# A change to a kernel

A Trainium2 kernel in raw Bass. Each change is traced through the code before it is run; then its result is given, and at the end why.

## The inputs

From the reference program:

~~~python
kernel_name = 'mk_cond_resid_d4_seqx_r4_9c0c0f'
~~~

The reference program's inputs, by name, type and shape:

~~~text
x: float32 [32, 64, 512]
itok_B_1_198: int32 [32]
itok_B_0_3: int32 [32]
itok_B_0_6: int32 [32]
itok_Bx257_0_4111: int32 [32, 257]
itok_B_37_3939: int32 [32]
L0_cond_weights: float32 [200, 64, 64]
L1_cond_W_base: float32 [512, 512]
L1_cond_Wt: float32 [512, 512]
L1_cond_A: float32 [4, 16, 512]
L1_cond_B_w: float32 [4, 512, 16]
L1_cond_Wp: float32 [512, 512]
L1_cond_scaling: float32 [4]
L2_cond_W: float32 [512, 512]
L2_cond_A: float32 [8, 16, 512]
L2_cond_Bm: float32 [8, 512, 16]
L2_cond_scalings: float32 [8]
L3_cond_Wq: float32 [512, 512]
L3_cond_Wk: float32 [256, 512]
L3_cond_Wv: float32 [256, 512]
L3_cond_Wo: float32 [512, 512]
L3_cond_q_norm_scale: float32 [64]
L3_cond_k_norm_scale: float32 [64]
L3_cond_k_blocks: float32 [4112, 4, 16, 64]
L3_cond_v_blocks: float32 [4112, 4, 16, 64]
~~~

## The kernel

This version passes the check below. Parts that the changes do not touch are left out, as marked.

~~~python
from contextlib import ExitStack
import numpy as np
# ... lines 3 to 8 stand in the diff
ACT = mybir.ActivationFunctionType
AX = mybir.AxisListType
NB, T, D, HD = 32, 64, 512, 64
NPAIR = 16
NG = 4
NBLK = 257
KVROWS = 4112 * 16
RO = 4
RQ = 3
RS, RP, RT = 3, 4, 3
LT, LV, LO, LF = 3, 5, 10, 11
# ... lines 20 to 49 left out
    def done(self, ins, s, *key):
        n = 1 if s in ("pe", "act", "dve", "pool") else 16
        self.count[s] = self.count.get(s, 0) + n
        ins.then_inc(self._sem(s), n)
        assert key not in self.new, key
        self.new[key] = (s, self.count[s])
    def need(self, eng, who, *key):
        s, v = self.known.get(key, ("pe", 0)) if self.known is not None else ("pe", 0)
        if self.known and key not in self.known:
            raise KeyError(key)
        if self.seen.get((who, s), 0) < v:
            self.seen[(who, s)] = v
            eng.wait_ge(self._sem(s), v)
class Ring:
    def __init__(self, banks):
        self.banks, self.n, self.readers, self.where = banks, 0, [()] * len(banks), {}
    def take(self, need, key, readers):
        i = self.n % len(self.banks)
        self.n += 1
        for r in self.readers[i]:
            need(*r)
        self.readers[i] = readers
        self.where[key] = self.banks[i]
        return self.banks[i]
def program(nc, book, X, W0, WB, WT, AT, BT, WP, W2, A2, V2D, WQKV, WO, KV, TBL, CFD, CID, FSD, SCR, out):
    ctx = ExitStack()
    with ctx:
        book.start(nc, ctx)
        def sb(name, shape, dt=F32):
            return ctx.enter_context(nc.sbuf_tensor(name, shape, dt))
        psum = [ctx.enter_context(nc.psum_tensor(f"ps{i}", [128, 512], F32)) for i in range(8)]
# ... lines 81 to 89 left out
        def f(name, p0=0, p1=128):
            a, b = FS[name]
# ... lines 92 to 121 stand in the diff
        t2 = sb("t2", [128, 512])
# ... lines 123 to 133 stand in the diff
        rs = sb("rs", [128, 128])
# ... lines 135 to 165 stand in the diff
        kvf = small[:, 0:1]
        rf = small[:, 1:2]
# ... lines 168 to 180 left out
        ringA = Ring(psum)
        ringS = Ring(psum[0:3])
        ringT = Ring(psum[3:6])
        ringO = Ring([psum[6]])
        ringF = Ring([psum[7]])
# ... lines 186 to 189 left out
        def _(pe):
            def need(*key):
                book.need(pe, "pe", *key)
# ... lines 193 to 203 stand in the diff
                        ins = mm(ps[:, p * 128:(p + 1) * 128], xs[:, p, fc * 128:(fc + 1) * 128], w0[:, G % 2, p, :],
                                 start=True, stop=True)
                    done(ins, "x1", G, fc)
            def factors():
# ... lines 208 to 217 left out
                ps = ringA.take(need, ("v1",), [("v1c",)])
                for j in range(4):
                    ins = mm(ps[0:64, :], bt[:, j, :], wp[:, j, :], start=(j == 0), stop=(j == 3))
# ... lines 221 to 249 stand in the diff
                ps = ringT.take(need, ("qt", p), [("qtc", p)])
                for gp in range(2):
# ... lines 252 to 271 left out
            def index_kill():
                need("CA")
                need("CB")
                need("vA")
                need("vB")
                ps = ringA.take(need, ("kill",), [("VA",), ("VB",)])
                mm(ps[:, 0:16], CA[:, 0:128], vA, start=True, stop=False)
                mm(ps[:, 0:16], CB[:, 0:128], vB, start=False, stop=True)
                mm(ps[0:32, 16:32], CA[:, 128:160], vA, start=True, stop=False)
                ins = mm(ps[0:32, 16:32], CB[:, 128:160], vB, start=False, stop=True)
                done(ins, "kill")
            def index_win():
# ... lines 284 to 286 left out
                for i in range(21):
                    mm(ps[0:32, i * 16:(i + 1) * 16], MA[:, i * 32:(i + 1) * 32], VA, start=True, stop=False)
                    ins = mm(ps[0:32, i * 16:(i + 1) * 16], MB[:, i * 32:(i + 1) * 32], VB[:, :], start=False, stop=True)
                done(ins, "win")
# ... lines 291 to 330 stand in the diff
                    need("old", b, c_)
                    need("patch", b, c_)
                need("new", p)
                for gp in range(2):
                    ps = ringT.take(need, ("kt", b, gp), [("ktc", b, gp)])
                    for c_ in range(2):
                        tr(ps[:, c_ * 128:(c_ + 1) * 128], KVo[:, p % RO, h * 2 + c_, gp * 128:(gp + 1) * 128], ident)
                    hs = slice(h * 64, h * 64 + 64)
                    ins = tr(ps[:, 256:320], KVn[hs, p % 4, gp * 128:(gp + 1) * 128], c("ident", h * 64, h * 64 + 64)[:, hs])
                    done(ins, "kt", b, gp)
            def scores(n):
                b, g = HEADS[n]
                p, h, gp, g2 = b // 2, b % 2, g // 2, g % 2
# ... lines 344 to 351 stand in the diff
                need("exp", n)
                ps = ringT.take(need, ("pt", n), [("ptc", n)])
# ... lines 354 to 372 left out
            def turn_out(b):
                need("oc", b)
                ps = ringT.take(need, ("ot", b), [("otc", b)])
                for gp in range(2):
# ... lines 377 to 383 stand in the diff
                       start=(k == 0), stop=False, skip_group_check=True)
# ... lines 385 to 402 stand in the diff
                if n % 8 == 0 and 2 <= n // 8 + 1 < NPAIR:
                    qt(n // 8 + 1)
                if n % 4 == 1 and n // 4 + 1 < NB:
# ... lines 406 to 417 left out
        def _(act):
            def need(*key):
                book.need(act, "act", *key)
            def done(ins, *key):
# ... lines 422 to 450 stand in the diff
                        need("ld", "n", p - 2)
                    done(nc.scalar.copy(nt[:, p % 2, 256:512], ringA.where[("kv", p)][:, 256:512]), "kvv", p)
# ... lines 453 to 457 left out
            def qsquare(p):
                need("q", p)
# ... lines 460 to 466 stand in the diff
            def qtc(p):
                need("qt", p)
                need("qzero")
                if p >= RQ:
# ... lines 471 to 497 stand in the diff
                    need("sp", n)
                    need("pzero")
                    if n >= RP:
# ... lines 501 to 504 left out
                if 0 <= m < 128 and m % 2 == 0:
                    need("pt", m)
# ... lines 507 to 512 stand in the diff
                    if p >= 2:
                        need("ld", "out", p - 2)
                    done(nc.scalar.copy(Fo[:, p % 2, :], ringF.where[("f", p)][:, :]), "fc", p)
        @block.vector
        def _(dve):
            def need(*key):
                book.need(dve, "dve", *key)
            def done(ins, *key):
# ... lines 521 to 526 stand in the diff
            need("ld", "ci")
            done(v.tensor_scalar(w0i[:, :], cint("cond"), 64, None, ALU.mult), "w0i0")
            step(v.tensor_scalar(ti[:, 0:1], cint("kvw"), 4, None, ALU.arith_shift_right), "ti0")
            done(v.tensor_scalar(ti[:, 1:2], cint("kvw"), 15, None, ALU.bitwise_and), "ti1")
            done(v.tensor_tensor(w0i[:, :], w0i[:, :], cint("c").to_broadcast([128, 16]), ALU.add), "w0i")
# ... lines 532 to 538 stand in the diff
            step(v.tensor_copy(rf, ti[:, 1:2]), "rf")
            step(v.tensor_scalar(oh, c("iota16", 0, 32), rf[0:32, :], None, ALU.is_equal), "oh")
# ... lines 541 to 544 left out
            def blockdiag(G):
                need("ld", "stage", G)
                if G >= 2:
                    need("x1", G - 2, 3)
# ... lines 549 to 555 stand in the diff
            ang = t1[:, :].rearrange("p (a d) -> p a d", a=16)
            kvt = small[:, 2:18]
            kvg = t2[:, 0:16]
# ... lines 559 to 564 left out
            for i, (dst, off) in enumerate(((sq[:, :], 0.0), (yy[:, :], 0.25))):
# ... lines 566 to 570 left out
                step(v.scalar_tensor_tensor(dst, n_, -C3, m_, ALU.mult, ALU.add), "rr", i, 5)
                if off:
                    step(v.tensor_scalar(dst, dst, float(np.pi / 2), None, ALU.add), "rr", i, 6)
# ... lines 574 to 586 stand in the diff
                                        c("iota16", 0, 32).unsqueeze(1).to_broadcast([32, 21, 16]), ALU.mult, ALU.add), "r336")
            done(v.tensor_tensor(E, blkf.unsqueeze(2).to_broadcast([32, 21, 32]),
                                 c("ident", 0, 32)[:, 0:32].unsqueeze(1).to_broadcast([32, 21, 32]), ALU.mult), "E")
            step(v.tensor_scalar(rows, r336[:, 0:256], oh[:, 0:1], None, ALU.mult), "rows", 0)
# ... lines 591 to 620 stand in the diff
                done(v.tensor_copy(bwB, ringA.where[("bw",)][0:32, 8:9]), "bwc")
                need("bwc")
                book.new[("bwd",)] = book.new[("bwc",)]
                a, b_ = ringA.where[("spA",)], ringA.where[("spB",)]
# ... lines 625 to 630 left out
            def survive():
                need("kill")
                ps = ringA.where[("kill",)]
                for nm, P, o, t_, v_, g_, V in (("A", 128, 0, tA, vA, gA, VA), ("B", 32, 16, tB, vB, gB, VB[:, :])):
                    step(v.tensor_scalar(t_, ps[0:P, o:o + 16], 0.0, None, ALU.is_equal), "alive", nm)
                    step(v.tensor_tensor(t_, t_, v_, ALU.mult), "alive2", nm)
                    done(v.tensor_tensor(V, t_, g_, ALU.mult), "V" + nm)
            def winners():
                need("win")
                step(v.tensor_copy(w336, ringA.where[("win",)][0:32, 0:336]), "w336")
                step(v.tensor_scalar(win, w336[:, 0:320], oh[:, 0:1], None, ALU.mult), "winner", 0)
                for k in range(1, 16):
                    w = min(320, 336 - k)
                    step(v.scalar_tensor_tensor(win[:, 0:w], w336[:, k:k + w], oh[:, k:k + 1], win[:, 0:w], ALU.mult,
                                                ALU.add), "winner", k)
# ... lines 646 to 653 stand in the diff
                done(v.tensor_copy(inw[64:128, :], pr[:, 1, :]), "inwd")
            def zc(G, s, z, mk, M):
# ... lines 656 to 681 stand in the diff
                    need(k0 + "y", p)
                    v.tensor_tensor(t1[:, 0:w].rearrange("p (h a d) -> p h a d", a=2, d=32), y,
                                    a.unsqueeze(1).to_broadcast([128, nh, 2, 32]), ALU.mult)
# ... lines 685 to 689 left out
                if 3 in parts:
                    need(k0 + "sum", p)
                    if k0 == "q" and p >= 2:
                        need("qt", p - 2)
# ... lines 694 to 760 stand in the diff
                    b = n // 4
                    need("s", n)
# ... lines 763 to 775 left out
                if 0 <= m < 128 and m % 4 == 3:
# ... lines 777 to 782 left out
                    done(v.tensor_tensor(Os[:, b % 2, :].rearrange("p (g d) -> p g d", g=4),
                                         ringO.where[("o", b)][:, 0:256].rearrange("p (g d) -> p g d", g=4),
# ... lines 785 to 797 stand in the diff
            def need(*key):
                book.need(pool, "pool", *key)
            off = bass.IndirectOffsetOnAxis
# ... lines 801 to 807 stand in the diff
                if G == 0:
                    need("ti")
# ... lines 810 to 812 left out
            def old(p):
                if p >= RO:
                    need("pv", 8 * (p - RO) + 7)
                for h in range(2):
                    for c_ in range(2):
                        b = 2 * p + h
                        ins = nc.gpsimd.indirect_dma_start(KVo[:, p % RO, h * 2 + c_, :], None, KV[:, :],
# ... lines 820 to 831 stand in the diff
                need("ld", "n", p)
# ... lines 833 to 846 left out
        def _(sp):
            def need(*key):
                book.need(sp, "sp", *key)
            def load(dst, src, *key):
                book.done(nc.sync.dma_start(dst, src), "d_" + "_".join(map(str, key)), "ld", *key)
# ... lines 852 to 855 left out
            load(xs, X[:, 0, :, :], "x", 0)
            load(wt, WT[:, :, :], "wt")
# ... lines 858 to 868 stand in the diff
                    load(xs, X[:, G + 1, :, :], "x", G + 1)
                for p in range(4 * G, 4 * G + 4):
# ... lines 871 to 878 stand in the diff
            for p in PAIRS:
                need("ld", "out", p)
# ... lines 881 to 908 left out
def _layout(i):
    a = {k: np.asarray(v) for k, v in i.items()}
    cf, cc = _constants()
    cond, i1, i2, kv = (a[k].astype(np.int32) for k in ("itok_B_1_198", "itok_B_0_3", "itok_B_0_6", "itok_B_37_3939"))
# ... lines 913 to 917 left out
        return np.repeat(v.reshape(16, 2).T, 64, axis=0)
# ... lines 919 to 938 left out
    wo = a["L3_cond_Wo"].T.reshape(2, 2, 2, 64, 512).transpose(0, 2, 1, 3, 4).reshape(512, 512)
# ... lines 940 to 981 left out
~~~

## The check

Each version is built for the chip and then run in the instruction-level simulator with its race detector on. The run must end, and the outputs must be finite and agree with the reference within bounds. A version can fail by a data race, a semaphore race, a deadlock, NaN or inf, wrong values, a read of memory that it has not written, or a refusal by the build. The simulator fills memory that was never written with NaN and refuses most reads of bytes that still belong to an earlier tile.

## Change 1, to the kernel above

~~~diff
--- before.py
+++ after.py
@@ -3,6 +3,8 @@
 import concourse.bass as bass
 from concourse import mybir
 F32 = mybir.dt.float32
+F32R = mybir.dt.float32r
+ARENA = 28160
 I32 = mybir.dt.int32
 U32 = mybir.dt.uint32
 ALU = mybir.AluOpType
@@ -92,30 +94,14 @@
             return fs[p0:p1, a:b]
         ident = c("ident")
         x3T = sb("x3T", [128, 4, 2048])
-        qT = sb("qT", [128, RQ, 2, 512])
-        tail = sb("tail", [128, 8, 512])
-        RA = sb("RA", [128, 5 * 2048])
-        wq = sb("wq", [128, 4, 1024])
-        wo = wq[:, :, 512:1024]
-        d1 = RA[:, 0:2048].rearrange("p (k n) -> p k n", k=4)
-        d2 = RA[:, 2048:4096].rearrange("p (k n) -> p k n", k=4)
-        xs = RA[:, 4096:6144].rearrange("p (k n) -> p k n", k=4)
-        x1T = RA[:, 6144:8192].rearrange("p (k n) -> p k n", k=4)
-        x2T = RA[:, 8192:10240].rearrange("p (k n) -> p k n", k=4)
-        wt = x3T[:, :, 1024:1536]
-        wp = x3T[:, :, 1536:2048]
+        sc = sb("sc", [128, 2, 512])
+        tr_ = sb("tr_", [128, 2, 2, 32])
+        KVo = sb("KVo", [128, RO, 4, 512])
         at = sb("at", [128, 4, 64])
         bt = sb("bt", [128, 4, 64])
-        v1 = sb("v1", [64, 512])
-        v2 = sb("v2", [128, 512])
-        z1 = sb("z1", [64, 512])
-        z2 = sb("z2", [128, 512])
-        stage = tail[:, 0:2, :].rearrange("p a (b n) -> p (a b) n", n=64)
         mk1 = sb("mk1", [64, 32])
         mk2 = sb("mk2", [128, 32])
         w0i = sb("w0i", [128, 16], I32)
-        qr = sb("qr", [128, 2, 512])
-        tab = {(n, h): sb(f"tab{n}{h}", [128, 16, 2, 32]) for n in "qk" for h in "ab"}
         sq = sb("sq", [128, 512])
         yy = sb("yy", [128, 512])
         t1 = sb("t1", [128, 512])
@@ -123,11 +109,6 @@
         ss = sb("ss", [128, 2, 8])
         gg = sb("gg", [128, 4, 2, 32])
         nt = sb("nt", [128, 2, 512])
-        KVo = sb("KVo", [128, RO, 4, 512])
-        lastKV = KVo[:, RO - 1, :, :].rearrange("p a n -> p (a n)")
-        w0 = lastKV[:, 0:1024].rearrange("p (a b n) -> p a b n", a=2, b=4)
-        u1 = lastKV[:, 1024:1280].rearrange("p (k n) -> p k n", k=4)
-        u2 = lastKV[:, 1280:1792].rearrange("p (k n) -> p k n", k=4)
         thr = sb("thr", [128, 32])
         nmx = sb("nmx", [128, 128])
         sm = sb("sm", [128, 128])
@@ -135,31 +116,67 @@
         io = sb("io", [128, 2, 32], U32)
         iw = sb("iw", [128, 2, 32], U32)
         inw = sb("inw", [128, 16], U32)
-        at_ = [0]
-        def ra(n, pattern, **k):
-            at_[0] += n
-            return RA[:, at_[0] - n:at_[0]].rearrange(pattern, **k)
-        ks = ra(1280, "p (r g n) -> p r g n", r=2, g=2)
-        Sp = ra(320 * RS, "p (r n) -> p r n", r=RS)
-        Pp = ra(384 * RP, "p (r n) -> p r n", r=RP)
-        PT = ra(384 * RT, "p (r n) -> p r n", r=RT)
-        Os = ra(512, "p (r n) -> p r n", r=2)
-        oT = ra(1024, "p (r g h n) -> p r g h n", r=2, g=2, h=2)
-        Fo = ra(1024, "p (r n) -> p r n", r=2)
-        mask = ra(640, "p (r n) -> p r n", r=2)
-        KVn = ra(2048, "p (r n) -> p r n", r=4)
-        tmp = tail[:, 2:8, :].rearrange("p a n -> p (a n)")
+        base = nc.sbuf_base
+        sb("arena", [128, ARENA])
+        def place(name, at_, shape, dt=F32):
+            n = int(np.prod(shape[1:]))
+            assert at_ + n <= ARENA, name
+            return nc.alloc_sbuf_tensor_at(name, shape, dt, offset=base + 4 * at_)
+        def halves(name, at_, shape):
+            n = int(np.prod(shape[1:]))
+            return place(name + "h", at_, shape, F32R), place(name + "l", at_ + n, shape, F32R)
+        d1 = halves("d1", 0, [128, 4, 512])
+        d2 = halves("d2", 4096, [128, 4, 512])
+        x2T = halves("x2T", 8192, [128, 4, 512])
+        x13 = halves("x13", 12288, [128, 4, 512])
+        wkv = halves("wkv", 16384, [128, 4, 512])
+        u1 = halves("u1", 20480, [128, 4, 64])
+        u2 = halves("u2", 20992, [128, 4, 128])
+        v1 = halves("v1", 22016, [64, 512])
+        v2 = halves("v2", 23040, [128, 512])
+        z1 = halves("z1", 24064, [64, 512])
+        z2 = halves("z2", 25088, [128, 512])
+        wq = place("wq", 26112, [128, 4, 512])
+        qTd = halves("qT", 0, [128, RQ, 2, 512])
+        qr = place("qr", 6144, [128, 2, 512])
+        wor = place("wor", 7168, [128, 2, 512])
+        ksd = halves("ks", 8192, [128, 2, 2, 320])
+        Sp = place("Sp", 10752, [128, RS, 320])
+        Pp = place("Pp", 11712, [128, RP, 384])
+        PT = place("PT", 13248, [128, RT, 384])
+        Os = place("Os", 14400, [128, 2, 256])
+        oTd = halves("oT", 14912, [128, 2, 2, 2, 128])
+        Fo = place("Fo", 16960, [128, 2, 512])
+        mask = place("mask", 17984, [128, 2, 320])
+        KVn = place("KVn", 18624, [128, 4, 512])
+        wo = halves("wo", 20672, [128, 4, 512])
+        def slot(i):
+            return KVo[:, i, :, :]
+        xs = x3T[:, :, 1536:2048]
+        wt = x3T[:, :, 1024:1536]
+        wp = slot(0)
+        wkr = slot(0)
+        d1r = slot(1)
+        d2r = slot(2)
+        last = slot(3).rearrange("p a n -> p (a n)")
+        w0 = last[:, 0:1024].rearrange("p (a b n) -> p a b n", a=2, b=4)
+        u2r = last[:, 1024:1536].rearrange("p (k n) -> p k n", k=4)
+        v2r = last[:, 1536:2048]
+        def stage(G):
+            return x3T[:, G // 2, 512 + (G % 2) * 256:768 + (G % 2) * 256].rearrange("p (a n) -> p a n", n=64)
+        tmp = slot(1).rearrange("p a n -> p (a n)")
+        tmq = slot(2).rearrange("p a n -> p (a n)")
         E = tmp[0:32, 0:672].rearrange("p (i b) -> p i b", b=32)
-        MA = tmp[:, 672:1344]
-        MB = tmp[0:32, 1344:2016]
-        CA = tmp[:, 2016:2176]
-        CB = tmp[0:32, 2176:2336]
-        r336 = tmp[0:32, 2336:2672]
-        w336 = tmp[0:32, 2672:3008]
-        idx = x3T[:, 1, 512:1024]
+        r336 = tmp[0:32, 672:1008]
+        w336 = tmp[0:32, 1008:1344]
+        CA = tmp[:, 1344:1504]
+        CB = tmp[0:32, 1504:1664]
+        MA = tmq[:, 0:672]
+        MB = tmq[0:32, 672:1344]
+        idx = x3T[:, 3, 512:1024]
         rows = idx[0:32, 0:256]
-        win = tail[0:32, 1, 0:320]
-        wine = tail[0:32, 0, 0:320]
+        win = x3T[0:32, 2, 512:832]
+        wine = x3T[0:32, 3, 512:832]
         small = sb("small", [128, 160])
         ti = sb("ti", [128, 24], I32)
         blk = sb("blk", [32, 21], I32)
@@ -193,11 +210,16 @@
             def done(ins, *key):
                 book.done(ins, "pe", *key)
             mm, tr = nc.tensor.matmul, nc.tensor.transpose
+            def three(ps, w, x, start, stop):
+                mm(ps, w[1], x[0], start=start, stop=False)
+                mm(ps, w[0], x[1], start=False, stop=False)
+                return mm(ps, w[0], x[0], start=False, stop=stop)
+            def part(t, *ix):
+                return tuple(a[ix] for a in t)
+            ALL = slice(None)
             def layer0(G):
                 need("ld", "x", G)
                 need("w0", G)
-                if G >= 1:
-                    need("x2", G - 1, 3)
                 for fc in range(4):
                     ps = ringA.take(need, ("x1", G, fc), [("x1c", G, fc)])
                     for p in range(4):
@@ -221,29 +243,33 @@
                 done(ins, "v1")
             def low(G, s, src, dense, u, z, v, M):
                 pre = ("x1c", "x2c")[s - 1]
+                R = slice(0, M)
                 ps = ringA.take(need, (f"z{s}", G), [(f"z{s}c", G)])
                 for k in range(4):
                     need(pre, G, k)
-                    ins = mm(ps[0:M, :], u[:, k, :], src[:, k, :], start=(k == 0), stop=(k == 3))
+                    ins = three(ps[0:M, :], part(u, ALL, k, ALL), part(src, ALL, k, ALL), k == 0, k == 3)
                 done(ins, f"z{s}", G)
                 for o in range(4):
-                    ps = ringA.take(need, (f"x{s + 1}", G, o), [(f"x{s + 1}c", G, o)])
+                    C = slice(o * 128, o * 128 + 128)
+                    ps = ringA.take(need, (f"x{s + 1}", G, o), [(f"x{s + 1}c", G, o), (f"x{s + 1}f", G, o)][:s])
                     for k in range(4):
-                        mm(ps[:, :], dense[:, k, o * 128:(o + 1) * 128], src[:, k, :], start=(k == 0), stop=False)
+                        three(ps[:, :], part(dense, ALL, k, C), part(src, ALL, k, ALL), k == 0, False)
                     need(f"z{s}c", G)
-                    ins = mm(ps[:, :], v[0:M, o * 128:(o + 1) * 128], z[0:M, :], start=False, stop=True)
+                    ins = three(ps[:, :], part(v, R, C), part(z, R, ALL), False, True)
                     done(ins, f"x{s + 1}", G, o)
             def kv(p):
                 G = p // 4
+                C = slice((p % 4) * 128, (p % 4) * 128 + 128)
                 ps = ringA.take(need, ("kv", p), [("kvv", p), ("ksq", p), ("ky", p)])
                 for k in range(4):
                     need("x3c", G, k)
-                    ins = mm(ps[:, :], x3T[:, k, p * 128:(p + 1) * 128], wq[:, k, 512:1024], start=(k == 0), stop=(k == 3))
+                    ins = three(ps[:, :], part(x13, ALL, k, C), part(wkv, ALL, k, ALL), k == 0, k == 3)
                 done(ins, "kv", p)
             def q(p):
-                ps = ringF.take(need, ("q", p), [("qsq", p), ("qy", p)])
+                ps = (ringA if p < 3 else ringF).take(need, ("q", p), [("qsq", p), ("qy", p)])
                 for k in range(4):
-                    ins = mm(ps[:, :], x3T[:, k, p * 128:(p + 1) * 128], wq[:, k, 0:512], start=(k == 0), stop=(k == 3))
+                    need("x3f", p // 4, k)
+                    ins = mm(ps[:, :], x3T[:, k, p * 128:(p + 1) * 128], wq[:, k, :], start=(k == 0), stop=(k == 3))
                 done(ins, "q", p)
             def qt(p):
                 need("qr", p)
@@ -291,40 +317,41 @@
             def index_winT():
                 need("wine")
                 i32 = c("ident", 0, 32)[:, 0:32]
-                ps = ringA.take(need, ("wt",), [("iwc",), ("inwc",), ("inwd",)])
+                ps = ringA.take(need, ("winT",), [("iwc",), ("inwc",), ("inwd",)])
                 for j in range(2):
                     tr(ps[:, j * 32:(j + 1) * 32], wine[:, j * 128:(j + 1) * 128], i32)
                 ins = tr(ps[0:64, 64:96], wine[:, 256:320], i32)
-                done(ins, "wt")
+                done(ins, "winT")
             need("ld", "cf")
             layer0(0)
             factors()
-            need("u1c")
-            need("d1")
-            need("ld", "u2")
             for G in range(NG):
                 if G == 0:
+                    need("u1c")
+                    need("d1")
                     need("v1c")
-                low(G, 1, x1T, d1, u1, z1, v1, 64)
+                low(G, 1, x13, d1, u1, z1, v1, 64)
                 if G == 0:
                     index_old()
-                if G < NG - 1:
-                    layer0(G + 1)
-                if G == 0:
                     need("d2")
-                    need("ld", "v2")
+                    need("u2c")
+                    need("v2c")
                     index_spread()
                 if G == 1:
                     index_winT()
                 low(G, 2, x2T, d2, u2, z2, v2, 128)
                 if G == 0:
+                    index_kill()
+                    need("wkv")
+                if G == NG - 1:
                     need("ld", "wq")
+                    q(0)
                 for p in range(4 * G, 4 * G + 4):
                     kv(p)
                 if G == 0:
-                    index_kill()
-                if G == 0:
                     index_win()
+                if G < NG - 1:
+                    layer0(G + 1)
             def keys(b):
                 p, h = b // 2, b % 2
                 for c_ in range(2):
@@ -344,8 +371,8 @@
                 need("qtc", p)
                 need("ktc", b, gp)
                 ps = ringS.take(need, ("s", n), [("sp", n)])
-                ins = mm(ps[:, 0:320], qT[:, p % RQ, g2, gp * 256 + h * 128:gp * 256 + h * 128 + 128], ks[:, b % 2, gp, :],
-                         start=True, stop=True)
+                C = slice(gp * 256 + h * 128, gp * 256 + h * 128 + 128)
+                ins = three(ps[:, 0:320], part(qTd, ALL, p % RQ, g2, C), part(ksd, ALL, b % 2, gp, ALL), True, True)
                 done(ins, "s", n)
             def turn(n):
                 b, g = HEADS[n]
@@ -377,7 +404,8 @@
                     ins = tr(ps[:, gp * 128:(gp + 1) * 128], Os[:, b % 2, gp * 128:(gp + 1) * 128], ident)
                 done(ins, "ot", b)
             def final(p):
-                need("ld", "wo")
+                need("wo", 0)
+                need("wo", 1)
                 ps = ringF.take(need, ("f", p), [("fc", p)])
                 for k in range(4):
                     mm(ps[:, k * 128:(k + 1) * 128], x3T[:, k, p * 128:(p + 1) * 128], ident, is_transpose=True,
@@ -385,18 +413,19 @@
                 need("otc", 2 * p)
                 need("otc", 2 * p + 1)
                 for k in range(4):
-                    ins = mm(ps[:, :], oT[:, p % 2, k // 2, k % 2, :], wo[:, k, :], start=False, stop=(k == 3),
-                             skip_group_check=True)
+                    w = part(oTd, ALL, p % 2, k // 2, k % 2, ALL)
+                    x = part(wo, ALL, k, ALL)
+                    for i, j in ((1, 0), (0, 1), (0, 0)):
+                        ins = mm(ps[:, :], w[i], x[j], start=False, stop=(k == 3 and i == j), skip_group_check=True)
                 done(ins, "f", p)
-            for r in (*ringA.readers,):
+            q(1)
+            q(2)
+            for r in ringA.readers[0:8]:
                 for k in r:
                     need(*k)
-            q(0)
-            q(1)
             qt(0)
-            q(2)
+            keys(0)
             qt(1)
-            keys(0)
             for n in range(128 + LF + 2):
                 if n % 8 == 2 and n >= 8 and n // 8 + 2 < NPAIR:
                     q(n // 8 + 2)
@@ -422,29 +451,39 @@
                 book.done(ins, "act", *key)
             need("ang")
             for n in range(2):
-                ins = nc.scalar.activation((t1, t2)[n][:, :], (sq, yy)[n][:, :], ACT.Sin)
+                ins = nc.scalar.activation(sc[:, n, :], (sq, yy)[n][:, :], ACT.Sin)
             done(ins, "sincos")
+            def high(dst, src, *key):
+                ins = nc.scalar.copy(dst, src)
+                done(ins, *key)
             def x1c(G):
-                if G >= 1:
-                    need("x2", G - 1, 3)
                 for fc in range(4):
                     need("x1", G, fc)
-                    done(nc.scalar.copy(x1T[:, fc, :], ringA.where[("x1", G, fc)][:, :]), "x1c", G, fc)
+                    high(x13[0][:, fc, :], ringA.where[("x1", G, fc)][:, :], "x1h", G, fc)
             x1c(0)
             need("u1")
-            done(nc.scalar.copy(u1[:, :, :].rearrange("p a b -> p (a b)"), ringA.where[("u1",)][:, 0:256]), "u1c")
+            high(u1[0][:, :, :].rearrange("p a b -> p (a b)"), ringA.where[("u1",)][:, 0:256], "u1h")
+            need("d1i")
+            for k in range(4):
+                high(d1[0][:, k, :], d1r[:, k, :], "d1h", k)
             for G in range(NG):
-                for o in (0, 2):
-                    if G >= 1:
-                        need("x3", G - 1, 3)
+                if G >= 1:
+                    x1c(G)
+                for o in range(4):
                     need("x2", G, o)
-                    done(nc.scalar.copy(x2T[:, o, :], ringA.where[("x2", G, o)][:, :]), "x2c", G, o)
-                if G < NG - 1:
-                    x1c(G + 1)
-                for o in (0, 2):
+                    high(x2T[0][:, o, :], ringA.where[("x2", G, o)][:, :], "x2h", G, o)
+                    if G == 0 and o == 0:
+                        need("d2i")
+                        for k in range(4):
+                            high(d2[0][:, k, :], d2r[:, k, :], "d2h", k)
+                for o in range(4):
                     need("x3", G, o)
-                    done(nc.scalar.copy(x3T[:, o, G * 512:(G + 1) * 512], ringA.where[("x3", G, o)][:, :]), "x3c", G, o)
-                need("tab")
+                    high(x13[0][:, o, :], ringA.where[("x3", G, o)][:, :], "x3h", G, o)
+                    done(nc.scalar.copy(x3T[:, o, G * 512:(G + 1) * 512], ringA.where[("x3", G, o)][:, :]), "x3f", G, o)
+                    if G == 0 and o == 0:
+                        need("ld", "wkv")
+                        for k in range(4):
+                            high(wkv[0][:, k, :], wkr[:, k, :], "wkvh", k)
                 for p in range(4 * G, 4 * G + 4):
                     need("kv", p)
                     if p >= 2:
@@ -460,7 +499,7 @@
                 need("kss", 15)
                 if p >= 1:
                     need("qss", p - 1)
-                done(nc.scalar.square(sq[:, :], ringF.where[("q", p)][:, :]), "qsq", p)
+                done(nc.scalar.square(sq[:, :], (ringA if p < 3 else ringF).where[("q", p)][:, :]), "qsq", p)
             def qroot(p):
                 need("qs1", p)
                 done(nc.scalar.sqrt(ss[:, 1, :], ss[:, 1, :]), "qroot", p)
@@ -471,27 +510,37 @@
                     need("s", 8 * (p - RQ) + 7)
                 for g2 in range(2):
                     a = slice(g2 * 64, g2 * 64 + 64)
-                    ins = nc.scalar.copy(qT[a, p % RQ, g2, :], ringT.where[("qt", p)][a, :])
-                done(ins, "qtc", p)
+                    ins = nc.scalar.copy(qTd[0][a, p % RQ, g2, :], ringT.where[("qt", p)][a, :])
+                done(ins, "qth", p)
+            def split_wo(i):
+                need("ld", "wo", i)
+                for k in range(2):
+                    ins = nc.scalar.copy(wo[0][:, 2 * i + k, :], wor[:, k, :])
+                done(ins, "woh", i)
+            def kth(b, gp):
+                need("kt", b, gp)
+                if b >= 2:
+                    need("s", 4 * (b - 2) + 1 + 2 * gp)
+                done(nc.scalar.copy(ksd[0][:, b % 2, gp, :], ringT.where[("kt", b, gp)][:, 0:320]), "kth", b, gp)
+            need("kv", 15)
             for p in range(3):
                 qsquare(p)
                 qroot(p)
-                if p >= 1:
-                    qtc(p - 1)
-            def ktc(b):
-                need("x3", 3, 3)
-                need("kt", b, 0)
-                if b >= 2:
-                    need("s", 4 * (b - 2) + 1)
-                done(nc.scalar.copy(ks[:, b % 2, 0, :], ringT.where[("kt", b, 0)][:, 0:320]), "ktc", b, 0)
-            ktc(0)
+                if p == 1:
+                    qtc(0)
+            kth(0, 0)
+            kth(0, 1)
+            qtc(1)
             for n in range(128 + LF + 6):
                 if n % 8 == 2 and n >= 8 and n // 8 + 2 < NPAIR:
                     qsquare(n // 8 + 2)
                 if n % 8 == 0 and 2 <= n // 8 + 1 < NPAIR:
                     qtc(n // 8 + 1)
                 if n % 4 == 1 and n // 4 + 1 < NB:
-                    ktc(n // 4 + 1)
+                    kth(n // 4 + 1, 0)
+                    kth(n // 4 + 1, 1)
+                if n in (4, 6):
+                    split_wo(n // 2 - 2)
                 if n % 8 == 3 and n >= 8 and n // 8 + 2 < NPAIR:
                     qroot(n // 8 + 2)
                 if n < 128:
@@ -507,6 +556,16 @@
                     if m >= RT:
                         need("pv", m - RT)
                     done(nc.scalar.copy(PT[:, m % RT, :], ringT.where[("pt", m)][:, 0:384]), "ptc", m)
+                if n >= LO and (n - LO) % 4 == 0 and (n - LO) // 4 < NB:
+                    b = (n - LO) // 4
+                    need("ot", b)
+                    if b >= 4:
+                        need("f", b // 2 - 2)
+                    for gp in range(2):
+                        ins = nc.scalar.copy(oTd[0][:, (b // 2) % 2, gp, :, (b % 2) * 64:(b % 2) * 64 + 64],
+                                             ringT.where[("ot", b)][:, gp * 128:(gp + 1) * 128].rearrange(
+                                                 "p (h t) -> p h t", h=2))
+                    done(ins, "oth", b)
                 if n - 5 >= LF and (n - 5 - LF) % 8 == 0 and (n - 5 - LF) // 8 < NPAIR:
                     p = (n - 5 - LF) // 8
                     need("f", p)
@@ -521,6 +580,7 @@
                 book.done(ins, "dve", *key)
                 return key
             v = nc.vector
+            ALL = slice(None)
             def step(ins, *key):
                 done(ins, *key)
                 need(*key)
@@ -532,7 +592,6 @@
             done(v.tensor_tensor(ti[:, 2:3], ti[:, 0:1], cint("b257"), ALU.add), "ti")
             done(v.memset(w0[:, :, :, :], 0.0), "w0z")
             done(v.memset(ones[:, :], 1.0), "ones")
-            done(v.memset(qT[:, :, :, :], 0.0), "qzero")
             need("ti1")
             need("ld", "cf")
             need("ld", "fs")
@@ -549,7 +608,7 @@
                 for h in range(2):
                     a = slice(h * 64, h * 64 + 64)
                     idb = c("ident", h * 64, h * 64 + 64)[:, a]
-                    ins = v.tensor_tensor(w0[a, G % 2, :, a], stage[a, 4 * G:4 * G + 4, :],
+                    ins = v.tensor_tensor(w0[a, G % 2, :, a], stage(G)[a, :, :],
                                           idb.unsqueeze(1).to_broadcast([64, 4, 64]), ALU.add)
                 done(ins, "w0", G)
             blockdiag(0)
@@ -574,13 +633,41 @@
                 step(v.tensor_scalar(dst, dst, 3.1415925, -3.1415925, ALU.min, ALU.max), "rr", i, 7)
             done(v.tensor_copy(gg[:, 0, 0, 0:1], dst[:, 0:1]), "ang")
             need("ang")
+            def low_half(t, ix, src, *key):
+                done(v.tensor_tensor(t[1][ix], src, t[0][ix], ALU.subtract), *key)
+            def x1l(G):
+                for fc in range(4):
+                    need("x1h", G, fc)
+                    low_half(x13, (ALL, fc, ALL), ringA.where[("x1", G, fc)][:, :], "x1c", G, fc)
+            def with_identity(nm, raw):
+                need("ld", nm)
+                for k in range(4):
+                    o = raw[:, k, k * 128:(k + 1) * 128]
+                    ins = v.tensor_tensor(o, o, ident, ALU.add)
+                done(ins, nm + "i")
+            def lows(nm, t, raw):
+                for k in range(4):
+                    need(nm + "h", k)
+                    ins = v.tensor_tensor(t[1][:, k, :], raw[:, k, :], t[0][:, k, :], ALU.subtract)
+                done(ins, nm)
+            x1l(0)
             for n, nm in enumerate(("qs", "ks")):
                 s2 = f(nm).rearrange("p (a b) -> p a b", a=2)
                 v.tensor_scalar(gg[:, 2 * n, :, :], s2, 1.0, 8.0, ALU.add, ALU.mult)
                 v.tensor_scalar(gg[:, 2 * n + 1, 0, :], s2[:, 1, :], 1.0, -8.0, ALU.add, ALU.mult)
                 ins = v.tensor_scalar(gg[:, 2 * n + 1, 1, :], s2[:, 0, :], 1.0, 8.0, ALU.add, ALU.mult)
             done(ins, "gg")
+            with_identity("d1", d1r)
+            need("u1h")
+            u = [t[:, :, :].rearrange("p a b -> p (a b)") for t in u1]
+            done(v.tensor_tensor(u[1], ringA.where[("u1",)][:, 0:256], u[0], ALU.subtract), "u1c")
+            lows("d1", d1, d1r)
+            need("v1")
+            step(v.tensor_scalar(t1[0:64, :], ringA.where[("v1",)][0:64, :], f("s1", 0, 64), None, ALU.mult), "v1s")
+            step(v.tensor_copy(v1[0][:, :], t1[0:64, :]), "v1h")
+            done(v.tensor_tensor(v1[1][:, :], t1[0:64, :], v1[0][:, :], ALU.subtract), "v1c")
             need("ld", "blk")
+            need("d1")
             step(v.tensor_copy(blkf, blk[:, :]), "blkf")
             step(v.scalar_tensor_tensor(r336.rearrange("p (i o) -> p i o", o=16),
                                         blkf.unsqueeze(2).to_broadcast([32, 21, 16]), 16.0,
@@ -591,30 +678,12 @@
             for k in range(1, 16):
                 step(v.scalar_tensor_tensor(rows, r336[:, k:k + 256], oh[:, k:k + 1], rows, ALU.mult, ALU.add), "rows", k)
             done(v.tensor_copy(kvf, rf), "rows")
-            need("v1")
-            done(v.tensor_scalar(v1[:, :], ringA.where[("v1",)][0:64, :], f("s1", 0, 64), None, ALU.mult), "v1c")
-            need("ld", "d1")
-            for k in range(4):
-                o = d1[:, k, k * 128:(k + 1) * 128]
-                ins = v.tensor_tensor(o, o, ident, ALU.add)
-            done(ins, "d1")
             for nm, P, t_, v_, g_, m16, val in (("A", 128, tA, vA, gA, "m16", "val"), ("B", 32, tB, vB, gB, "m16b", "valb")):
                 step(v.tensor_scalar(t_, c("iota16", 0, P), c(m16, 0, P), rf[0:P, :], ALU.add, ALU.subtract), "t", nm)
                 v.tensor_scalar(v_, t_, 0.0, None, ALU.is_ge)
                 step(v.tensor_scalar(g_, t_, 63.0, None, ALU.is_le), "le", nm)
                 step(v.tensor_tensor(v_, v_, g_, ALU.mult), "v" + nm)
                 step(v.tensor_scalar(g_, t_, c(val, 0, P), None, ALU.add), "g", nm)
-            need("sincos")
-            need("gg")
-            sin = t1[:, :].rearrange("p (a d) -> p a d", a=16).unsqueeze(2).to_broadcast([128, 16, 2, 32])
-            cos = t2[:, :].rearrange("p (a d) -> p a d", a=16).unsqueeze(2).to_broadcast([128, 16, 2, 32])
-            for n, nm in enumerate("qk"):
-                v.tensor_tensor(tab[nm, "a"][:, :, :, :], cos, gg[:, 2 * n, :, :].unsqueeze(1).to_broadcast([128, 16, 2, 32]),
-                                ALU.mult)
-                ins = v.tensor_tensor(tab[nm, "b"][:, :, :, :], sin,
-                                      gg[:, 2 * n + 1, :, :].unsqueeze(1).to_broadcast([128, 16, 2, 32]), ALU.mult)
-            done(ins, "tab")
-            need("tab")
             def match():
                 need("bw")
                 v.tensor_copy(bwA, ringA.where[("bw",)][:, 0:1])
@@ -646,8 +715,8 @@
                 step(v.tensor_scalar(wine, win, 0.0, SKIP, ALU.is_equal, ALU.mult), "wine0")
                 step(v.scalar_tensor_tensor(wine, win, -1.0, wine, ALU.add, ALU.add), "wine")
             def indices():
-                need("wt")
-                ps = ringA.where[("wt",)]
+                need("winT")
+                ps = ringA.where[("winT",)]
                 done(v.tensor_copy(iw[:, :, :].rearrange("p a b -> p (a b)"), ps[:, 0:64]), "iwc")
                 pr = ps[0:64, 64:96].rearrange("p (a b) -> p b a", b=2)
                 done(v.tensor_copy(inw[0:64, :], pr[:, 0, :]), "inwc")
@@ -656,26 +725,30 @@
                 need(f"z{s}", G)
                 need("mk1")
                 need("mk2")
-                if G >= 1:
-                    need(f"x{s + 1}", G - 1, 3)
-                done(v.tensor_tensor(z[0:M, :].rearrange("p (b t) -> p b t", b=8),
+                step(v.tensor_tensor(t1[0:M, :].rearrange("p (b t) -> p b t", b=8),
                                      ringA.where[(f"z{s}", G)][0:M, :].rearrange("p (b t) -> p b t", b=8),
-                                     mk[0:M, 8 * G:8 * G + 8].unsqueeze(2).to_broadcast([M, 8, 64]), ALU.mult), f"z{s}c", G)
+                                     mk[0:M, 8 * G:8 * G + 8].unsqueeze(2).to_broadcast([M, 8, 64]), ALU.mult), f"z{s}m", G)
+                step(v.tensor_copy(z[0][0:M, :], t1[0:M, :]), f"z{s}h", G)
+                done(v.tensor_tensor(z[1][0:M, :], t1[0:M, :], z[0][0:M, :], ALU.subtract), f"z{s}c", G)
             def rope(kind, p, nh, dst, parts=(0, 1, 2, 3)):
                 w = nh * 64
                 k0 = kind[0]
                 r = ss[:, 0 if k0 == "k" else 1, 0:nh]
                 y = yy[:, 0:w].rearrange("p (h a d) -> p h a d", a=2, d=32)
-                a, b_ = tab[k0, "a"][:, p, :, :], tab[k0, "b"][:, p, :, :]
+                a, b_ = tr_[:, 0, :, :], tr_[:, 1, :, :]
                 if 0 in parts:
                     need(k0 + "sq", p)
                     step(v.tensor_reduce(r, sq[:, 0:w].rearrange("p (h d) -> p h d", d=64), AX.X, ALU.add), k0 + "ss", p)
                     done(v.tensor_scalar(r, r, 64e-6, None, ALU.add), k0 + "s1", p)
                 if 1 in parts:
+                    o = 0 if k0 == "q" else 2
+                    for i in range(2):
+                        v.tensor_tensor(tr_[:, i, :, :], sc[:, 1 - i, 32 * p:32 * p + 32].unsqueeze(1).to_broadcast([128, 2, 32]),
+                                        gg[:, o + i, :, :], ALU.mult)
                     need(k0 + "root", p)
                     step(v.reciprocal(r, r), k0 + "s2", p)
                     done(v.tensor_tensor(yy[:, 0:w].rearrange("p (h d) -> p h d", d=64),
-                                         (ringA if k0 == "k" else ringF).where[(kind, p)][:, 0:w].rearrange(
+                                         (ringA if k0 == "k" or p < 3 else ringF).where[(kind, p)][:, 0:w].rearrange(
                                              "p (h d) -> p h d", d=64),
                                          r.unsqueeze(2).to_broadcast([128, nh, 64]), ALU.mult), k0 + "y", p)
                 if 2 in parts:
@@ -694,67 +767,97 @@
                     done(v.tensor_tensor(dst, t1[:, 0:w], t2[:, 0:w], ALU.add), {"k": "kr", "q": "qr"}[k0], p)
             def rope_q(p, *parts):
                 rope("q", p, 8, qr[:, p % 2, :], parts)
+            need("sincos")
+            need("gg")
             for G in range(NG):
-                if G + 1 < NG:
-                    blockdiag(G + 1) if G == 0 else None
+                if G >= 1:
+                    x1l(G)
                 zc(G, 1, z1, mk1, 64)
-                for o in (1, 3):
-                    need("x2", G, o)
-                    if G >= 1:
-                        need("x3", G - 1, 3)
-                    done(v.tensor_copy(x2T[:, o, :], ringA.where[("x2", G, o)][:, :]), "x2c", G, o)
+                if G == 0:
+                    blockdiag(1)
+                    with_identity("d2", d2r)
+                    need("ld", "v2")
+                    need("ld", "u2")
+                    step(v.tensor_scalar(v2r, v2r, f("s2"), None, ALU.mult), "v2s")
+                    v.tensor_copy(v2[0][:, :], v2r)
+                    step(v.tensor_copy(u2[0][:, :, :], u2r), "uvh")
+                    done(v.tensor_tensor(v2[1][:, :], v2r, v2[0][:, :], ALU.subtract), "v2c")
+                    done(v.tensor_tensor(u2[1][:, :, :], u2r, u2[0][:, :, :], ALU.subtract), "u2c")
+                for o in range(4):
+                    need("x2h", G, o)
+                    low_half(x2T, (ALL, o, ALL), ringA.where[("x2", G, o)][:, :], "x2c", G, o)
+                    if G == 0 and o == 0:
+                        lows("d2", d2, d2r)
                 if G == 0:
                     need("io")
                     done(v.tensor_copy(io[:, :, :].rearrange("p a b -> p (a b)"), ringA.where[("io",)][:, 0:64]), "ioc")
-                    need("ld", "d2")
-                    for k in range(4):
-                        o = d2[:, k, k * 128:(k + 1) * 128]
-                        ins = v.tensor_tensor(o, o, ident, ALU.add)
-                    done(ins, "d2")
-                    need("ld", "v2")
-                    done(v.tensor_scalar(v2[:, :], v2[:, :], f("s2"), None, ALU.mult), "v2")
+                    need("d2")
                     match()
-                    blockdiag(2)
+                if G == 1:
                     blockdiag(3)
-                    winners_after = True
-                if G == 1:
                     indices()
                 zc(G, 2, z2, mk2, 128)
-                for o in (1, 3):
-                    need("x3", G, o)
-                    done(v.tensor_copy(x3T[:, o, G * 512:(G + 1) * 512], ringA.where[("x3", G, o)][:, :]), "x3c", G, o)
+                for o in range(4):
+                    need("x3h", G, o)
+                    low_half(x13, (ALL, o, ALL), ringA.where[("x3", G, o)][:, :], "x3c", G, o)
+                    if G == 0 and o == 0:
+                        lows("wkv", wkv, wkr)
+                if G == 0:
+                    survive()
                 for p in range(4 * G, 4 * G + 4):
                     if p >= 2:
                         need("ld", "n", p - 2)
                     rope("kv", p, 4, nt[:, p % 2, 0:256])
                 if G == 0:
-                    survive()
-                if G == 0:
                     winners()
+                    blockdiag(2)
             need("x3", 3, 3)
-            for r in range(3):
+            for i in range(2):
+                ins = v.memset(qTd[i][:, :, :, :].bitcast(F32), 0.0)
+            done(ins, "qzero")
+            need("kv", 15)
+            for r in range(RP):
                 ins = v.memset(Pp[:, r, 320:384], 0.0)
             done(ins, "pzero")
             for r in range(2):
                 ins = v.tensor_copy(mask[:, r, 256:320], c("band")[:, 256:320])
             done(ins, "mask0")
+            def ktl(b, gp):
+                need("kth", b, gp)
+                low_half(ksd, (ALL, b % 2, gp, ALL), ringT.where[("kt", b, gp)][:, 0:320], "ktc", b, gp)
+            def qtl(p):
+                need("qth", p)
+                for g2 in range(2):
+                    a = slice(g2 * 64, g2 * 64 + 64)
+                    ins = v.tensor_tensor(qTd[1][a, p % RQ, g2, :], ringT.where[("qt", p)][a, :], qTd[0][a, p % RQ, g2, :],
+                                          ALU.subtract)
+                done(ins, "qtc", p)
+            def lows_wo(i):
+                need("woh", i)
+                for k in range(2):
+                    ins = v.tensor_tensor(wo[1][:, 2 * i + k, :], wor[:, k, :], wo[0][:, 2 * i + k, :], ALU.subtract)
+                done(ins, "wo", i)
             def maskb(b):
                 done(v.scalar_tensor_tensor(mask[:, b % 2, 0:256], c("iotac"), thr[:, b:b + 1], c("band")[:, 0:256],
                                             ALU.add, ALU.min), "mask", b)
-            def ktc(b):
-                need("kt", b, 1)
-                if b >= 2:
-                    need("s", 4 * (b - 2) + 3)
-                done(v.tensor_copy(ks[:, b % 2, 1, :], ringT.where[("kt", b, 1)][:, 0:320]), "ktc", b, 1)
             rope_q(0, 0, 1, 2, 3)
             rope_q(1, 0, 1, 2, 3)
-            rope_q(2, 0, 1, 2, 3)
             maskb(0)
-            ktc(0)
+            rope_q(2, 0)
+            qtl(0)
+            ktl(0, 0)
+            ktl(0, 1)
+            rope_q(2, 1, 2, 3)
+            qtl(1)
             for n in range(128 + LF + 2):
+                if n % 8 == 0 and 2 <= n // 8 + 1 < NPAIR:
+                    qtl(n // 8 + 1)
                 if n % 4 == 1 and n // 4 + 1 < NB:
-                    ktc(n // 4 + 1)
+                    ktl(n // 4 + 1, 0)
+                    ktl(n // 4 + 1, 1)
                     maskb(n // 4 + 1)
+                if n in (4, 6):
+                    lows_wo(n // 2 - 2)
                 if n >= 8 and n // 8 + 2 < NPAIR and n % 8 in (3, 4, 5, 6):
                     rope_q(n // 8 + 2, n % 8 - 3)
                 if n < 128:
@@ -785,13 +888,11 @@
                                          rs[:, 4 * b:4 * b + 4].unsqueeze(2).to_broadcast([128, 4, 64]), ALU.mult), "oc", b)
                 if n >= LO and (n - LO) % 4 == 0 and (n - LO) // 4 < NB:
                     b = (n - LO) // 4
-                    need("ot", b)
-                    if b >= 4:
-                        need("f", b // 2 - 2)
-                    h = b % 2
+                    need("oth", b)
                     for gp in range(2):
-                        ins = v.tensor_copy(oT[:, (b // 2) % 2, gp, :, h * 64:h * 64 + 64],
-                                            ringT.where[("ot", b)][:, gp * 128:(gp + 1) * 128].rearrange("p (h t) -> p h t", h=2))
+                        ix = (ALL, (b // 2) % 2, gp, ALL, slice((b % 2) * 64, (b % 2) * 64 + 64))
+                        ins = v.tensor_tensor(oTd[1][ix], ringT.where[("ot", b)][:, gp * 128:(gp + 1) * 128].rearrange(
+                            "p (h t) -> p h t", h=2), oTd[0][ix], ALU.subtract)
                     done(ins, "otc", b)
         @block.gpsimd
         def _(pool):
@@ -801,7 +902,7 @@
             need("w0i")
             for G in range(4):
                 for p in range(4 * G, 4 * G + 4):
-                    ins = nc.gpsimd.indirect_dma_start(stage[:, p, :], None, W0[:, :],
+                    ins = nc.gpsimd.indirect_dma_start(stage(G)[:, p % 4, :], None, W0[:, :],
                                                        off(ap=w0i[:, p:p + 1].bitcast(U32), axis=0))
                     book.done(ins, f"g_w{G}", "stage", p)
                 book.new[("ld", "stage", G)] = book.new[("stage", 4 * G + 3)]
@@ -820,12 +921,15 @@
                                                            off(ap=io[:, c_, b:b + 1], axis=0))
                         book.done(ins, f"g_o{(p % RO)}_{h}{c_}", "old", b, c_)
             need("ioc")
+            need("iwc")
+            need("wkv")
+            need("winT")
             for p in range(RO):
                 if p == RO - 1:
                     need("x1", 3, 3)
-                    need("z2", 3)
+                    need("u2c")
+                    need("v2c")
                 old(p)
-            need("iwc")
             need("inwc")
             need("inwd")
             for p in PAIRS:
@@ -858,11 +962,13 @@
             load(at[:, :, :], AT[:, :, :], "at")
             load(wp, WP[:, :, :], "wp")
             load(bt[:, :, :], BT[:, :, :], "bt")
-            load(d1, WB[:, :, :], "d1")
-            load(u2[:, :, :], A2[:, :, :], "u2")
-            load(v2[:, :], V2D[:, :], "v2")
-            load(d2, W2[:, :, :], "d2")
-            load(wq[:, :, :], WQKV[:, :, :], "wq")
+            load(d1r, WB[:, :, :], "d1")
+            load(u2r, A2[:, :, :], "u2")
+            load(v2r, V2D[:, :], "v2")
+            load(d2r, W2[:, :, :], "d2")
+            load(wq[:, :, :], WQKV[:, :, 0:512], "wq")
+            need("v1")
+            load(wkr, WQKV[:, :, 512:1024], "wkv")
             for G in range(NG):
                 if G + 1 < NG:
                     need("x1", G, 3)
@@ -871,8 +977,9 @@
                     need("kr", p)
                     need("kvv", p)
                     load(SCR[p * 128:(p + 1) * 128, :], nt[:, p % 2, :], "n", p)
-            need("kv", 15)
-            load(wo, WO[:, :, :], "wo")
+            load(wor[:, :, :], WO[:, 0:2, :], "wo", 0)
+            need("wo", 0)
+            load(wor[:, :, :], WO[:, 2:4, :], "wo", 1)
             for p in PAIRS:
                 need("fc", p)
                 load(out[p * 128:(p + 1) * 128, :], Fo[:, p % 2, :], "out", p)
~~~

### Trace

1. Hunks in order.
- Top: adds `F32R` and `ARENA = 28160`.
- Buffers: one arena with phase-1 and phase-2 placements. KVo slots 0 to 3 and parts of `x3T` serve as staging. `tab` becomes `sc` and `tr_`.
- PE: `three` (hi/lo products), `low`, `kv` from `x13`, `q` on `ringA` for p < 3, `winT` renamed, and `layer0(G + 1)` after `kv`. The drain over `ringA.readers[0:8]` now follows `q(1)` and `q(2)`.
- PE: `scores` and `final` use three products, with `wo` in two keys.
- ACT: high halves (`x1h`, `x2h`, `x3h`, `wkvh`, `qth`, `kth`, `oth`, `woh`), an extra `x3f` copy, and a new prologue with `if p == 1: qtc(0)`.
- DVE: low halves for each, staged identities, per-pair rope tables, and a new prologue.
- Pool: new waits before `old`. SP: loads into slots and split `wkv` and `wo` loads.

2. Arena placement, in words.
- Phase 1: d1 0–4096, d2 to 8192, x2T to 12288, x13 to 16384, wkv to 20480, u1 to 20992, u2 to 22016. Then v1 to 23040, v2 to 24064, z1 to 25088, z2 to 26112, wq to 28160, exactly ARENA.
- Phase 2: qT 2×3072 to 6144, qr to 7168, wor to 8192, ks 2×1280 to 10752, Sp to 11712, Pp 1536 to 13248, PT to 14400, Os to 14912. Then oT to 16960, Fo to 17984, mask to 18624, KVn to 20672, wo to 24768.
- Neither list overlaps itself, and `wq` is clear of phase 2.

3. SBUF size. The named replaced buffers, with the unchanged `x3T`, were 180224 B. The new ones, again with `x3T`, are 112640 + 32768 + 32768 + 4096 + 512 = 182784 B, a growth of 2560 B. The constant block is left out, so the total cannot be formed.

4. Is `x13` overwritten while it is read? `x3h(G,o)` waits `("x3", G, o)`. The Trainium skill states that matmuls complete in program order, so the `low(G,1)` readers are finished. `x1h(G+1,fc)` waits `("x1", G+1, fc)`, issued after `kv(4G..4G+3)`. For G = 0 that is after kv 3; for G = 2 it is after kv 11. The PE order closes this.

5. Are staging regions consumed before `x3f` lands on them?
- `x3f(1)` writes columns 512:1024. `stage(2)` and `stage(3)` lie there for k = 1; `blockdiag(2)` ends trip G=0 and `blockdiag(3)` precedes `zc(1, 2, ...)`. The x3 matmuls need `z2c`, so both reads come first.
- `wine` is read by `index_winT`, before `low(1, 2, ...)`.
- `wkr` overwrites `wp` after `need("v1")`.

6. Do ACT and DVE read one bank at once? After `x3h(G,o)`, ACT copies the same bank again for `x3f` while DVE runs `low_half` for `x3c` on it. DVE waits only for `x3h`. The skill says such read–read access of one bank and quadrant collides on silicon. Neither access writes, and whether the simulator's detector reports it cannot be settled from the printed lines. It stays a possible second fault. The x2 banks are ordered, `x2h` then `x2c`, with one ACT read each.

7. Early ordering for a cycle.
- ACT after `x2h(0,0)` waits `d2i`; DVE makes it in trip 0 after `zc(0, 1, ...)`, whose `z1` PE issues before x2.
- DVE `match` waits `bw`; PE's `index_spread` needs `d2`, `u2c` and `v2c`, all earlier on DVE.
- ACT waits `ld wkv`; SP waits `v1` before that load.
- `blockdiag(3)` waits `("x1", 1, 3)`, issued at the end of PE's trip 0. No cycle is visible here.

8. The phase boundary on PE. It runs `q(0)` (trip 3), the kv products, then `q(1)`, `q(2)`, and then:
`for r in ringA.readers[0:8]:` / `for k in r: need(*k)`.
`ringA = Ring(psum)` has eight banks, so the slice covers every entry. The call `q(2)` takes a bank from `ringA` because p < 3, and `take` stores `self.readers[i] = readers` with `[("qsq", 2), ("qy", 2)]`. Nothing takes from `ringA` afterwards to replace that. PE therefore waits for `qsq 2` and `qy 2` before `qt(0)`. Before the change, the loop stood ahead of `q(0)`, and q used `ringF`.

9. Who produces `qsq 2`? ACT, in order: p=0 does `qsquare(0)`, `qroot(0)`; p=1 does `qsquare(1)`, `qroot(1)`, then `qtc(0)`; p=2 does `qsquare(2)`. `qtc(0)` begins with `need("qt", 0)`. PE issues `qt(0)` only after the wait in step 8. So ACT waits for `qt 0` while `qsq 2` lies behind it, and PE waits for `qsq 2` while `qt 0` lies behind it.

10. Can the book skip that wait? `need` omits a wait only when `seen` for (pe, act) already covers the count. The ACT increment of `qsq 2` follows that of `qth 0`, and PE has seen nothing that late. During the dry pass `known` is None, giving `("pe", 0)`, so no wait is emitted there; the real pass has the value and emits it.

11. The DVE side repeats the ring. Its order is `rope_q(0, ...)`, `rope_q(1, ...)`, `maskb(0)`, `rope_q(2, 0)`, `qtl(0)`, `ktl(0, 0)`, `ktl(0, 1)`, `rope_q(2, 1, 2, 3)`. `rope_q(2, 0)` already needs `qsq 2`. Even past it, `qtl(0)` needs `qth 0`, and `qy 2` comes only in `rope_q(2, 1, ...)`. PE needs `qy 2` before `qt(0)`: a second cycle through the same loop.

12. Remaining places.
- The `wor` reuse waits `wo 0`, made at n = 4, and `split_wo(1)` runs at n = 6.
- `ksd` slot b % 2 is rewritten after the score of b − 2 for its gp.
- `oTd` waits `("f", b // 2 - 2)`, two pairs back.
- The qT zeroing by `bitcast(F32)` feeds an fp32r operand; the skill states no rule on it.

13. Weighing. The cycle PE `qsq 2` → ACT `qtc(0)` → PE `qt(0)` depends on no timing and needs no left-out line. The step 6 overlap comes earlier in time, but its detection is uncertain. The forecast is a deadlock at the boundary between projection and attention.

Verdict before the run: it deadlocks (chance of passing: 4 in 100).

### Result

The version failed with a data race.

~~~text
PsumBankConflict: PSUM bank conflict (core 0): DVE READ(ps0) and the earlier Activation READ(ps0) both use PSUM bank 0, partitions 0-31, and nothing orders them: the earlier instruction is Activation instruction #21 and engine DVE is only synchronized with Activation instructions through #20.
Prior Instruction I-3394 : ACT TensorCopy out=[dt.float32@x3T_set:[[8192, 128], [1, 512]]] in=[dt.float32@ps0_set:[[512, 128], [1, 512]]]  update:S[s_act]++1
Current Instruction I-4559 : DVE TensorTensor wait:S[s_act]>=19 out=[dt.float32r@x13l_56_set:[[2048, 128], [1, 512]]] in=[dt.float32@ps0_set:[[512, 128], [1, 512]], dt.float32r@x13h_55_set:[[2048, 128], [1, 512]]] op=AluOpType.subtract  update:S[s_dve]++1
~~~

## Trying a fix

Step 6 found this: ACT #21 reads `ps0` for `x3f`; DVE's `x3c` subtract waits only for count 19, and ACT is known through #20. DVE must wait for `x3f`. Steps 8 to 11's separate cycle also needs cutting: drain before `q(2)`, with `q(2)` on `ringF`.

~~~diff
--- before.py
+++ after.py
@@ -267,5 +267,5 @@
                 done(ins, "kv", p)
             def q(p):
-                ps = (ringA if p < 3 else ringF).take(need, ("q", p), [("qsq", p), ("qy", p)])
+                ps = (ringA if p < 2 else ringF).take(need, ("q", p), [("qsq", p), ("qy", p)])
                 for k in range(4):
                     need("x3f", p // 4, k)
@@ -420,8 +420,8 @@
                 done(ins, "f", p)
             q(1)
-            q(2)
             for r in ringA.readers[0:8]:
                 for k in r:
                     need(*k)
+            q(2)
             qt(0)
             keys(0)
@@ -500,5 +500,5 @@
                 if p >= 1:
                     need("qss", p - 1)
-                done(nc.scalar.square(sq[:, :], (ringA if p < 3 else ringF).where[("q", p)][:, :]), "qsq", p)
+                done(nc.scalar.square(sq[:, :], (ringA if p < 2 else ringF).where[("q", p)][:, :]), "qsq", p)
             def qroot(p):
                 need("qs1", p)
@@ -749,5 +749,5 @@
                     step(v.reciprocal(r, r), k0 + "s2", p)
                     done(v.tensor_tensor(yy[:, 0:w].rearrange("p (h d) -> p h d", d=64),
-                                         (ringA if k0 == "k" or p < 3 else ringF).where[(kind, p)][:, 0:w].rearrange(
+                                         (ringA if k0 == "k" or p < 2 else ringF).where[(kind, p)][:, 0:w].rearrange(
                                              "p (h d) -> p h d", d=64),
                                          r.unsqueeze(2).to_broadcast([128, nh, 64]), ALU.mult), k0 + "y", p)
@@ -799,5 +799,5 @@
                 zc(G, 2, z2, mk2, 128)
                 for o in range(4):
-                    need("x3h", G, o)
+                    need("x3f", G, o)
                     low_half(x13, (ALL, o, ALL), ringA.where[("x3", G, o)][:, :], "x3c", G, o)
                     if G == 0 and o == 0:
~~~

ACT issues `x3f` straight after `x3h` with no wait between, so the later DVE wait adds no cycle and orders both bank reads. The drain then asks only for `qsq 1` and `qy 1`, which precede both `qtc(0)` and `qtl(0)`, while `q(2)` uses drained bank 7. Space is unchanged. The main risk is arena reuse: `KVn` lies over `wkv`, and the waits of its gathers are partly left out, so another race may show. Chance of passing: 60 in 100.

The patched version passed the check.

The pass confirms that the patched version meets no unordered bank read and ends; it was not run on a chip. The patch cures the race by a real order, and gives up DVE's start of the `x3c` subtract during ACT's `x3f` copy. It also takes `q(2)` out of `ringA` and issues it after the drain. The drain does not ask for `qsq 1` and `qy 1` alone, as the try says: its eight entries also hold the readers of the last x3 products, of `q(0)` and of kv 12 to 15. No run tested that half alone, or showed the deadlock. The `KVn` race named as a risk did not appear.

## Why change 1 failed

The deciding rule is the Trainium skill's PSUM page: two engines on one bank and 32-partition quadrant at the same time collide, reads against reads included. Before the change each x3 bank had one reading engine, ACT for `o` in (0, 2) and DVE for `o` in (1, 3), so no such pair existed.

On a chip, overlapping reads raise `PSUM_COLLISION` and mostly return wrong data, so a run would be harmed when the two overlap, which is likely here since both start once `x3h` is complete. No chip run is shown.

The trace in hindsight. Step 6 found the exact pair and then left it open: "whether the simulator's detector reports it cannot be settled from the printed lines." That doubt was given too much weight. Step 6 had already cited the skill's read-against-read rule, and the check runs with its race detector on and fails a version for a data race, though its text does not name PSUM bank conflicts. The missing order was in print: `x3f` has its own key and DVE waited only for `x3h`. Step 6 also called the case "possible", although no line orders the pair on any schedule.

Step 13 then ranked the later deadlock first, although it noted that the overlap comes earlier in time.

Steps 8 to 11 hold on recount, but no run reached that cycle: the race stopped the first run, and the patched version no longer has it. There the drain stands ahead of `q(2)`, so `qt(0)` no longer waits behind `qsq 2` and `qy 2`.

To carry over. When a change makes two engines access one PSUM bank in the same 32-partition quadrant, check that the second engine waits for the first engine's last access there, because even two reads count as a conflict. Rank such an unordered pair ahead of a deadlock that lies later in the program.
